# A change to a kernel

A Trainium2 kernel in raw Bass. Each change is traced through the code before it is run; then its result is given, and at the end why.

## The inputs

The reference program's inputs, by name, type and shape:

~~~text
x: float32 [2, 128, 256]
ctx_1024: float32 [2, 2048, 128]
mask_BxS2_bf1: bool [2, 2048]
L0_xattn_Wq: float32 [256, 2048]
L0_xattn_Wk: float32 [128, 1024]
L0_xattn_Wv: float32 [128, 1024]
L0_xattn_Wo: float32 [2048, 256]
L0_attn_W_in: float32 [256, 512]
L0_attn_conv_w: float32 [256, 256, 4]
L0_attn_conv_b: float32 [256]
L0_attn_W_x: float32 [256, 160]
L0_attn_W_dt: float32 [128, 256]
L0_attn_b_dt: float32 [256]
L0_attn_A_log: float32 [256, 16]
L0_attn_D: float32 [256]
L0_attn_W_out: float32 [256, 256]
L0_ffn_w1: float32 [1024, 256]
L0_ffn_w2: float32 [256, 1024]
L1_xattn_Wq: float32 [256, 256]
L1_xattn_bq: float32 [256]
L1_xattn_Wk: float32 [128, 256]
L1_xattn_bk: float32 [256]
L1_xattn_Wv: float32 [128, 256]
L1_xattn_bv: float32 [256]
L1_xattn_Wkv_dca: float32 [128, 512]
L1_xattn_bkv_dca: float32 [512]
L1_xattn_qn_w: float32 [16]
L1_xattn_qn_b: float32 [16]
L1_xattn_kn_w: float32 [16]
L1_xattn_kn_b: float32 [16]
L1_xattn_kn_dca_w: float32 [16]
L1_xattn_kn_dca_b: float32 [16]
L1_xattn_Wo: float32 [256, 256]
L1_xattn_bo: float32 [256]
L1_attn_qkv: float32 [256, 768]
L1_attn_o_proj: float32 [256, 256]
L1_attn_gamma: float32 [256]
L1_attn_beta: float32 [256]
L1_ffn_gate_W_packed: int32 [2048, 128]
L1_ffn_gate_scales: float32 [2048, 8]
L1_ffn_up_W_packed: int32 [2048, 128]
L1_ffn_up_scales: float32 [2048, 8]
L1_ffn_down_W_packed: int32 [256, 1024]
L1_ffn_down_scales: float32 [256, 64]
L2_xattn_Wq: float32 [256, 2048]
L2_xattn_Wk: float32 [128, 1024]
L2_xattn_Wv: float32 [128, 1024]
L2_xattn_Wo: float32 [2048, 256]
L2_attn_q_w: float32 [256, 256]
L2_attn_q_b: float32 [256]
L2_attn_k_w: float32 [256, 256]
L2_attn_k_b: float32 [256]
L2_attn_v_w: float32 [256, 256]
L2_attn_v_b: float32 [256]
L2_attn_o_w: float32 [256, 256]
L2_attn_o_b: float32 [256]
L2_attn_q_norm_gamma: float32 [16]
L2_attn_q_norm_beta: float32 [16]
L2_attn_k_norm_gamma: float32 [16]
L2_attn_k_norm_beta: float32 [16]
L2_ffn_norm_w: float32 [256]
L2_ffn_router_w: float32 [32, 256]
L2_ffn_w1: float32 [32, 256, 256]
L2_ffn_w2: float32 [32, 128, 256]
L2_ffn_sg: float32 [256, 256]
L2_ffn_su: float32 [256, 256]
L2_ffn_sd: float32 [256, 256]
L3_xattn_Wq: float32 [256, 2048]
L3_xattn_Wk: float32 [128, 1024]
L3_xattn_Wv: float32 [128, 1024]
L3_xattn_Wo: float32 [2048, 256]
L3_attn_in_proj_w: float32 [1288, 256]
L3_attn_out_proj_w: float32 [256, 512]
L3_attn_D: float32 [8]
L3_attn_dt_bias: float32 [8]
L3_attn_A_log: float32 [8]
L3_attn_bnorm_w: float32 [128]
L3_attn_cnorm_w: float32 [128]
L3_attn_ln_w: float32 [256]
L3_attn_ln_b: float32 [256]
L3_ffn_gate_w: float32 [8, 256]
L3_ffn_w13: float32 [8, 512, 256]
L3_ffn_w2: float32 [8, 256, 256]
L3_ffn_sw1: float32 [256, 256]
L3_ffn_sw2: float32 [256, 256]
L3_ffn_sw3: float32 [256, 256]
L3_ffn_expert_bias: float32 [8]
~~~

## The kernel

This version passes the check below. Parts that the changes do not touch are left out, as marked.

~~~python
from collections import namedtuple
from contextlib import ExitStack
import numpy as np
import concourse.bass as bass
from concourse import mybir
from concourse.alu_op_type import AluOpType as ALU
ACT = mybir.ActivationFunctionType
AX_X = mybir.AxisListType.X
F32 = mybir.dt.float32
BF16 = mybir.dt.bfloat16
F16 = mybir.dt.float16
I32 = mybir.dt.int32
U8 = mybir.dt.uint8
P = 128
B = 2
D = 256
DC = D // P
T = B * P
# ... lines 19 to 42 left out
def begin(nc, stack, dram):
# ... lines 44 to 48 left out
    k.xn = sb("xn", [P, B, D])
    k.xnT = sb("xnT", [P, DC, T])
    k.ident = sb("ident", [P, P])
# ... lines 52 to 62 left out
    k.mv = sb("mv", [P, B, 2])
    k.std = sb("std", [P, 2, B])
    k.rstd = sb("rstd", [P, 2, B])
# ... lines 66 to 68 left out
    k.ps = stack.enter_context(nc.psum_tensor("ps", [P, 8, 512], F32))
# ... lines 70 to 81 left out
    k.ln = k.xt = 0
    return k
def moments(k, dve, chain, x):
    for b in range(B):
        last = k.nc.vector.bn_stats(k.stats[:, b, :], x[:, b, :])
    chain(last)
    for b in range(B):
        last = k.nc.vector.bn_aggr(k.mv[:, b, :], k.stats[:, b, :])
    chain(last)
def ln_vector(k, dve, x, out, eps, n):
    nc, g = k.nc, k.g
    chain = Chain(dve, g.dve_chain, k.dve_n)
    moments(k, dve, chain, x)
    nc.vector.tensor_scalar(k.rstd[:, 0, :], k.mv[:, :, 1], eps, None, ALU.add).then_inc(g.var_ready, 1)
# ... lines 96 to 104 stand in the diff
    k.nc.scalar.activation(k.std[:, 0, :], k.rstd[:, 0, :], ACT.Sqrt, bias=k.zero[:]).then_inc(k.g.std_ready, 1)
def ln_twice_vector(k, dve, x, once, twice, eps, n):
# ... lines 107 to 109 left out
    nc.vector.tensor_scalar(k.rstd[:, 0, :], k.mv[:, :, 1], eps, None, ALU.add)
    nc.vector.tensor_scalar(k.rstd[:, 1, :], k.mv[:, :, 1], 1.0 + eps, eps * eps, ALU.mult, ALU.add)\
        .then_inc(g.var_ready, 1)
    dve.wait_ge(g.std_ready, n + 1)
    chain(nc.vector.reciprocal(k.rstd[:], k.std[:]))
    for out, which in ((twice, 1), (once, 0)):
# ... lines 116 to 124 stand in the diff
    act.wait_ge(k.g.var_ready, n + 1)
    k.nc.scalar.activation(k.std[:], k.rstd[:], ACT.Sqrt, bias=k.zero[:]).then_inc(k.g.std_ready, 1)
def keep_busy(k, bank, count, data=None):
# ... lines 128 to 143 stand in the diff
    for name in names:
        src = k.dram[name]
        n = src.shape[1]
        dst = k.arena[slot][:, at:at + n]
        if src.dtype != F32:
            dst = dst.bitcast(src.dtype)
        if dst.dtype == I32:
            sp.dma_start(dst, src).then_inc(k.g.codes_loaded, 16)
        elif src.shape[0] == 8:
            sp.dma_start(dst[0:8, 0:MLP], src[:, 0:MLP]).then_inc(k.g.scale_rows, 16)
            for a in range(8):
                sp.dma_start(dst[16 * a:16 * a + 16, MLP:], src[a, MLP:].partition_broadcast(16)).then_inc(sem, 16)
                k.w_count[slot] += 16
        else:
            sp.dma_start(dst, src[0].partition_broadcast(P) if src.shape[0] == 1 else src).then_inc(sem, 16)
# ... lines 159 to 169 left out
    at, out = 0, []
# ... lines 171 to 199 left out
def xattn_layer(k, name, slot, loaded, stage_loads):
    nc, g = k.nc, k.g
    n = k.ln
    ps = k.ps
# ... lines 204 to 208 left out
    with ExitStack() as stack:
# ... lines 210 to 257 left out
        with nc.Block() as block:
# ... lines 259 to 306 left out
            def _(pe):
# ... lines 308 to 316 stand in the diff
                    elif first:
# ... lines 318 to 322 left out
                    for h in range(2):
                        for c in range(DC):
                            last = nc.tensor.matmul(PREP[:, h * T:(h + 1) * T], wq[j][:, h, c, :], k.xnT[:, c, :],
# ... lines 326 to 440 left out
                out_last(1)
# ... lines 442 to 448 stand in the diff
                    nc.scalar.copy(qT[:].rearrange("p h t -> p (h t)"), PREP).then_inc(s.qT_ready, 1)
# ... lines 450 to 461 left out
                def p_high(i, u, half, early):
                    at = slice(half * CTX // 2, (half + 1) * CTX // 2)
# ... lines 464 to 472 left out
                def values_copy(i, h, early):
# ... lines 474 to 476 left out
                    nc.scalar.copy(oh[:], TAIL[h % 2]).then_inc(s.oh_ready, 1)
                def last_copy(part, half):
                    act.wait_ge(s.last_psum, 2 * part + half + 1)
                    act.wait_ge(s.mixed, XH * B - 2)
                    nc.scalar.copy(pt[:, 1, part, half * KT // 2:(half + 1) * KT // 2, :], TURNED[2 * part + half])\
                        .then_inc((s.last_hi, s.last_lo1)[part], 1)
                if opening:
                    act.wait_ge(g.keys_loaded1, 16)
                    nc.scalar.copy(k.ctxT[:, 0, 1, :], raw_context(k, 1)[0]).then_inc(g.keys_high1, 1)
# ... lines 486 to 492 left out
                def values_copy_last(b):
# ... lines 494 to 496 left out
                    nc.scalar.copy(oh[:, at], TAIL[1 - b][:, at]).then_inc(s.oh_ready, 1)
# ... lines 498 to 520 left out
                if opening:
                    for b, (landed, done) in enumerate(((g.values_loaded0, g.values_high0), (g.values_loaded1, g.values_high1))):
                        act.wait_ge(landed, 16)
                        nc.scalar.copy(rows_of(0, b), raw_context(k, b)[1]).then_inc(done, 1)
# ... lines 525 to 542 left out
            def _(pool):
                if opening:
                    constants_pool(k, pool)
                    for b, done in enumerate((g.values_high0, g.values_high1)):
                        pool.wait_ge(done, 1)
                        for half in range(2):
                            at = slice(half * CTX // 2, (half + 1) * CTX // 2)
                            nc.gpsimd.tensor_tensor(rows_of(1, b)[:, at], raw_context(k, b)[1][:, at], rows_of(0, b)[:, at],
                                                    ALU.subtract).then_inc(g.values_low, 1)
# ... lines 552 to 554 left out
            def _(dve):
# ... lines 556 to 567 left out
                def q_low(i, j):
                    dve.wait_ge(s.qk_high, 2 * i + j + 1)
                    nc.vector.scalar_tensor_tensor(qk[:, j, 1, :, :].rearrange("p h t -> p (h t)"), PREP, QUP,
                                                   qk[:, j, 0, :, :].rearrange("p h t -> p (h t)"),
                                                   ALU.mult, ALU.subtract).then_inc(s.qk_ready, 1)
# ... lines 573 to 594 left out
                def p_low(i, u, half, early):
# ... lines 596 to 599 left out
                    nc.vector.scalar_tensor_tensor(pp[:, u % 2, 1, at], sm[:, u % 2, at], rr[:, u % 2:u % 2 + 1],
                                                   pp[:, u % 2, 0, at], ALU.mult, ALU.subtract).then_inc(s.p_low, 1)
# ... lines 602 to 621 left out
                def keys_low(b, half, high):
                    at = slice(half * CTX // 2, (half + 1) * CTX // 2)
                    dve.wait_ge((g.keys_high0, g.keys_high1)[b], high)
                    nc.vector.tensor_tensor(k.ctxT[:, 1, b, at], raw_context(k, b)[0][:, at], k.ctxT[:, 0, b, at],
                                            ALU.subtract).then_inc((g.keys_low0, g.keys_low1)[b], 1)
# ... lines 627 to 677 left out
def mamba_layer(k, name, slot, loaded, stage_loads):
    nc, g, ps, n = k.nc, k.g, k.ps, k.ln
# ... lines 680 to 685 left out
    with ExitStack() as stack:
# ... lines 687 to 715 left out
        with nc.Block() as block:
            @block.sync
            def _(sp):
                stage_loads(sp)
            @block.gpsimd
# ... lines 721 to 727 stand in the diff
                    pool.wait_ge(s.three_ready, i + 1)
                nc.gpsimd.tensor_copy(sel, three[:].rearrange("p (n o) -> p n o", o=1)
# ... lines 730 to 736 left out
                nc.gpsimd.tensor_tensor(split[64:96, 0, :], rest[64:96, :], split[64:96, 1, :], ALU.subtract)                    .then_inc(s.bc_split, 1)
            @block.tensor
# ... lines 739 to 747 stand in the diff
                            last = nc.tensor.matmul(ps[:, m // 2, (m % 2) * T:(m % 2 + 1) * T],
                                                    w_in[:, c, m * P:(m + 1) * P], k.xnT[:, c, :],
# ... lines 750 to 777 left out
                def spread(bank, first, sem):
# ... lines 779 to 804 left out
                for b in range(B):
                    for c in range(DC):
                        nc.tensor.matmul(ps[:, 4 + b, c * P:(c + 1) * P], xs[:, c, b * P:(b + 1) * P], k.ident[:],
                                         start=(c == 0), stop=False, skip_group_check=True)
                for i, (first, end) in enumerate(LAST_STATES):
# ... lines 810 to 819 left out
                                     start=False, stop=True, skip_group_check=True).then_inc(s.out_psum, 1)
# ... lines 821 to 827 stand in the diff
                wait_weights(k, act, slot, loaded)
                act.wait_ge(s.xz_psum, 1)
                act.wait_ge(s.pad_zero, 1)
                for c in range(DC):
                    last = nc.scalar.copy(xcp[:, c, :, MK - 1:],
# ... lines 833 to 839 left out
                nc.scalar.copy(dr, ps[:, 3, 0:T]).then_inc(s.dr_ready, 1)
# ... lines 841 to 854 left out
                nc.scalar.copy(flat(sr[:]), ps[:, 1, :]).then_inc(s.gate_ready, 1)
# ... lines 856 to 871 left out
            def _(dve):
# ... lines 873 to 881 left out
                nc.vector.tensor_tensor(rest, ps[0:COPIES, 4, 0:T], split[:, 0, :], ALU.subtract).then_inc(s.bc_high, 1)
# ... lines 883 to 958 left out
def bit_layer(k, name, slot, loaded, stage_loads):
    nc, g, ps, n = k.nc, k.g, k.ps, k.ln
# ... lines 961 to 963 left out
    with ExitStack() as stack:
# ... lines 965 to 982 left out
        with nc.Block() as block:
# ... lines 984 to 1023 left out
            def _(act):
# ... lines 1025 to 1036 left out
                nc.scalar.copy(flat(xqT[:]), psb[:, 1, 0:DC * T]).then_inc(s.xqT_ready, 1)
# ... lines 1038 to 1046 left out
                for b in range(B):
                    act.wait_ge(s.hqT_psum, b + 1)
                    for half in range(2):
                        at = slice(half * FC // 2, (half + 1) * FC // 2)
                        nc.scalar.copy(hqT[:, at, b * P:(b + 1) * P], c3(psb[:, 6 + b, 0:FH], FC)[:, at, :])\
                            .then_inc(s.hqT_ready, 1)
            @block.vector
            def _(dve):
                nc.vector.memset(magic[:, 0:1], MAGIC)
                nc.vector.memset(magic[:, 1:2], -MAGIC)
                ln_vector(k, dve, k.x, k.xn, LN_EPS, n)
# ... lines 1058 to 1061 left out
                def act_scale(j, b, src):
                    chain(nc.vector.tensor_reduce(am[:, j, b:b + 1], src, AX_X, ALU.max, apply_absolute_value=True))
# ... lines 1064 to 1070 stand in the diff
                        .then_inc(s.xq_ready, 1)
                for b in range(B):
# ... lines 1073 to 1087 left out
def causal_layer(k, name, slot, loaded, stage_loads):
    nc, g, ps, n = k.nc, k.g, k.ps, k.ln
    qkv, wo, gamma, beta = pieces(k, slot, (DC * 3 * D, DC * D, DC, DC))
    qkv, wo = c3(qkv, DC), c3(wo, DC)
    with ExitStack() as stack:
# ... lines 1093 to 1106 left out
        with nc.Block() as block:
            @block.sync
            def _(sp):
                stage_loads(sp)
# ... lines 1111 to 1117 stand in the diff
                                                   y[:, b, c * P:(c + 1) * P], k.ident[:])
                last.then_inc(s.yT_psum, 1)
# ... lines 1120 to 1162 left out
            def _(act):
# ... lines 1164 to 1171 left out
                nc.scalar.copy(flat(qkT[:, 1, :, :]), ps[:, 2, :]).then_inc(s.q_ready, 1)
                act.wait_ge(s.v_psum, 1)
                nc.scalar.copy(flat(v[:]), ps[:, 3, :]).then_inc(s.v_ready, 1)
# ... lines 1175 to 1180 left out
                nc.scalar.copy(flat(pT[:]), ps[:, 5, 0:T]).then_inc(s.pT_ready, 1)
                act.wait_ge(s.o_psum, 1)
                nc.scalar.copy(flat(oT[:]), ps[:, 6, :]).then_inc(s.o_ready, 1)
# ... lines 1184 to 1210 left out
def fp4_layer(k, name, slot, loaded, stage_loads):
    nc, g, ps, n = k.nc, k.g, k.ps, k.ln
# ... lines 1213 to 1221 left out
    with ExitStack() as stack:
# ... lines 1223 to 1232 left out
        with nc.Block() as block:
# ... lines 1234 to 1242 left out
                                        pattern=[[-1, P]], channel_multiplier=16).then_inc(s.sel_ready, 1)
# ... lines 1244 to 1255 stand in the diff
                for q in range(NG):
# ... lines 1257 to 1260 left out
                    for gu in range(2):
                        for c in range(DC):
                            last = nc.tensor.matmul(ps[:, BANKS[q % RING], gu * T:(gu + 1) * T],
                                                    wgu[:, gu, c, at:at + D - 1:2], k.xnT[:, c, :],
# ... lines 1265 to 1275 left out
            def _(act):
# ... lines 1277 to 1280 left out
                    nc.scalar.mul(ints[:, at:at + width], low, 4097.0).then_inc(s.z_ready, 1)
# ... lines 1282 to 1288 stand in the diff
                    act.wait_ge(s.g_psum, q + 1)
# ... lines 1290 to 1294 left out
            def _(dve):
                ln_vector(k, dve, k.x, k.xn, LN_EPS, n)
# ... lines 1297 to 1342 left out
NH, HW = 16, 16
# ... lines 1344 to 1349 left out
def heads_layer(k, name, slot, loaded, stage_loads):
    nc, g, ps, n = k.nc, k.g, k.ps, k.ln
    wq, wk, wv, wo, cols, bq, bk, bv, bo = pieces(k, slot, (DC * D,) * 4 + (4,) + (D,) * 4)
    wq, wk, wv, wo = (c3(w, DC) for w in (wq, wk, wv, wo))
    GROUPS = B * NH // 4
    with ExitStack() as stack:
# ... lines 1356 to 1372 left out
        with nc.Block() as block:
            @block.sync
            def _(sp):
                stage_loads(sp)
# ... lines 1377 to 1387 stand in the diff
                                                    w[:, c, :], start=(c == 0), stop=(c == DC - 1))
                    last.then_inc(s.q_psum, 1)
                for b in range(B):
                    for c in range(DC):
                        last = nc.tensor.matmul(ps[:, 3, b * D:(b + 1) * D], k.xnT[:, c, b * P:(b + 1) * P],
                                                wv[:, c, :], start=(c == 0), stop=(c == DC - 1))
                last.then_inc(s.v_psum, 1)
                for b in range(B):
# ... lines 1396 to 1398 left out
                    for j in range(2):
                        for c in range(DC):
                            last = nc.tensor.transpose(ps[:, 4 + b, (j * DC + c) * P:(j * DC + c + 1) * P],
                                                       qk[:, b, j, 8 * c:8 * c + 8, :].rearrange("p h d -> p (h d)"),
                                                       k.ident[:])
# ... lines 1404 to 1438 left out
                for c in range(DC):
                    for b in range(B):
                        last = nc.tensor.transpose(ps[:, 4, c * T + b * P:c * T + (b + 1) * P],
                                                   of[:, b, c * P:(c + 1) * P], k.ident[:])
# ... lines 1443 to 1449 left out
                last.then_inc(s.out_psum, 1)
# ... lines 1451 to 1457 stand in the diff
                                         bias=k.zero[:]).then_inc(s.sq_ready, 1)
# ... lines 1459 to 1461 left out
                def queries(b):
                    act.wait_ge(s.qkT_psum, b + 1)
                    nc.scalar.activation(flat(qT[:, b, :, :]), ps[:, 4 + b, 0:DC * P], ACT.Identity,
                                         bias=cols[:, 2:3], scale=cols[:, 0:1]).then_inc(s.qT_ready, 1)
# ... lines 1466 to 1474 left out
                for u in range(GROUPS):
# ... lines 1476 to 1481 left out
                    nc.scalar.copy(flat(pT[:, u % 2, :, :]), ps[:, 1 + u % 2, :]).then_inc(s.pT_ready, 1)
# ... lines 1483 to 1490 left out
                nc.scalar.copy(flat(oT[:]), ps[:, 4, :]).then_inc(s.oT_ready, 1)
            @block.vector
            def _(dve):
# ... lines 1494 to 1496 left out
                nc.vector.tensor_scalar(hs[:, 0, :], k.hm[:, 0:8], cols[:, 1:2], None, ALU.mult).then_inc(s.h_ready, 1)
                nc.vector.tensor_scalar(hs[:, 1, :], k.hm[:, 0:8], cols[:, 3:4], None, ALU.mult).then_inc(s.h_ready, 1)
                def both(b):
                    return qk[:, b, :, :, :].rearrange("p j h d -> p (j h) d")
                for b in range(B):
# ... lines 1502 to 1509 left out
                    nc.vector.tensor_tensor(both(b), both(b), per_head(mean), ALU.subtract).then_inc(s.sub_ready, 1)
# ... lines 1511 to 1528 left out
                def centre(u):
# ... lines 1530 to 1534 left out
                    nc.vector.tensor_tensor(p[:, u % 2, :, :], sc,
                                            mx[:, u, :].rearrange("p (h a) -> p h a", a=1).broadcast_to([P, 4, P]),
                                            ALU.subtract).then_inc(s.p_cent, 1)
# ... lines 1538 to 1559 left out
def moe_layer(k, name, slot, loaded, stage_loads):
    nc, g, ps, n = k.nc, k.g, k.ps, k.ln
# ... lines 1562 to 1564 left out
    with ExitStack() as stack:
# ... lines 1566 to 1597 left out
        with nc.Block() as block:
# ... lines 1599 to 1609 left out
            def _(pe):
# ... lines 1611 to 1623 left out
                last.then_inc(s.l_psum, 1)
# ... lines 1625 to 1654 left out
            def _(act):
# ... lines 1656 to 1670 left out
                def act_high(e):
# ... lines 1672 to 1674 left out
                    nc.scalar.copy(ap[:, e % 3, 0, :], av[:, e % 3, :]).then_inc(s.a_high, 1)
# ... lines 1676 to 1684 left out
                nc.scalar.copy(flat(hT[:]), ps[:, 0, :]).then_inc(s.hT_ready, 1)
                nc.scalar.copy(flat(hTp[:, 0, :, :]), ps[:, 0, :]).then_inc(s.hT_high, 1)
# ... lines 1687 to 1696 left out
            def _(pool):
                def w2_low(e):
                    pool.wait_ge(s.w2_scaled, e + 1)
                    nc.gpsimd.tensor_tensor(parts[:, e % DEEP, 1, UP:], w2s[:, e % 2, :], parts[:, e % DEEP, 0, UP:], ALU.subtract)\
# ... lines 1701 to 1703 left out
                for e in range(MALL):
                    pool.wait_ge(s.a_high, e + 1)
                    nc.gpsimd.tensor_tensor(ap[:, e % 3, 1, :], av[:, e % 3, :], ap[:, e % 3, 0, :], ALU.subtract)\
# ... lines 1707 to 1709 left out
            @block.vector
            def _(dve):
# ... lines 1712 to 1718 stand in the diff
                                                   parts[:, e % DEEP, 0, 0:UP], ALU.mult, ALU.subtract)\
                        .then_inc(s.w_low, 1)
                for b in range(B):
                    last = nc.vector.tensor_tensor_reduce(h[:, b, :], k.xn[:, b, :], k.xn[:, b, :], 1.0, 0.0,
# ... lines 1723 to 1727 left out
                for b in range(B):
                    last = nc.vector.scalar_tensor_tensor(h[:, b, :], k.xn[:, b, :], ms[:, b:b + 1], norm_w,
# ... lines 1730 to 1733 left out
                nc.vector.tensor_tensor(flat(hTp[:, 1, :, :]), ps[:, 0, :], flat(hTp[:, 0, :, :]), ALU.subtract)\
# ... lines 1735 to 1737 left out
                dve.wait_ge(s.l_psum, 1)
                lg = ps[:, 1, 0:B * ME].rearrange("p (b e) -> p b e", b=B)
                chain(nc.vector.tensor_reduce(mx[:], lg, AX_X, ALU.max))
                nc.vector.tensor_tensor(sc[:], lg, mx[:].rearrange("p (b a) -> p b a", a=1).broadcast_to([P, B, ME]),
                                        ALU.subtract).then_inc(s.l_cent, 1)
                nc.vector.tensor_tensor(k.x[:], k.x[:], k.xn[:], ALU.add).then_inc(s.x_started, 1)
# ... lines 1744 to 1802 left out
LAST = 16
# ... lines 1804 to 1815 left out
def fine_xattn_layer(k, name, slot, loaded, stage_loads):
    nc, g, ps, n = k.nc, k.g, k.ps, k.ln
    wq, wkv, wdca, wo, cols, bq, bkv, bdca, bo, qnw, qnb, knw, knb = pieces(
# ... lines 1819 to 1825 left out
    with ExitStack() as stack:
# ... lines 1827 to 1865 left out
        dst = sb("dst", [B * LAST, 2, NH])
# ... lines 1867 to 1879 left out
        part = sb("part", [P, 4, HW])
# ... lines 1881 to 1885 left out
        def banks(gi):
# ... lines 1887 to 1889 left out
        with nc.Block() as block:
# ... lines 1891 to 1910 left out
            def _(pool):
# ... lines 1912 to 1936 left out
                for gi in range(GROUPS):
# ... lines 1938 to 1945 left out
                    nc.gpsimd.tensor_tensor(mine[:, :, 1, :], knf[:, gi % 2, :, :, :].rearrange("p t h d -> p (t h) d"),
                                            high, ALU.subtract).then_inc(s.k_low, 1)
# ... lines 1948 to 1967 left out
            def s_task(task):
                quarter, pair, which = task // 4, task // 2 % 2, task % 2
# ... lines 1970 to 1972 left out
            def _(pe):
# ... lines 1974 to 1988 left out
                def scores(first, end):
                    for task in range(first, end):
                        G, at, pair, which, bank = s_task(task)
# ... lines 1992 to 2037 left out
                def turn_mixed(G, bank):
                    pe.wait_ge(s.o_copied, G + 1)
                    nc.tensor.transpose(ps[:, bank, 0:P], osb[:], k.ident[:]).then_inc(s.o_psum, 1)
                def turn_out(G, b, cs, bank):
                    pe.wait_ge(s.o_ready, G + 1)
                    for c in cs:
                        last = nc.tensor.transpose(ps[:, bank, c * P:(c + 1) * P], o[:, b, c * P:(c + 1) * P], k.ident[:])
# ... lines 2045 to 2052 left out
                pe.wait_ge(s.b_ready, 1)
                pe.wait_ge(s.set, 1)
# ... lines 2055 to 2061 stand in the diff
                        pe.wait_ge(s.dT_ready, 1)
                        pe.wait_ge(s.q_turned, 16)
                        for p in range(2):
                            pe.wait_ge(turned[p], 16 * GROUPS // 4)
                    if gi >= EARLY:
                        scores(3 * (gi - EARLY), 3 * (gi - EARLY) + 3)
# ... lines 2068 to 2074 stand in the diff
                                                        wq[:, c, :], start=(c == 0), stop=(c == DC - 1))
                        last.then_inc(s.q_psum, 1)
# ... lines 2077 to 2079 left out
                    if gi == 2:
                        pe.wait_ge(s.w_low, 2)
                        pe.wait_ge(s.set, 2)
                        for a, (cp, wpart) in enumerate(PARTS):
# ... lines 2084 to 2086 left out
                    if gi == 7:
                        pe.wait_ge(s.dn_ready, 1)
                        for c in range(DC):
                            last = nc.tensor.transpose(ps[:, 5, c * B * LAST:(c + 1) * B * LAST],
                                                       kvd[:, 0, 8 * c:8 * c + 8, :].rearrange("p h d -> p (h d)"),
                                                       k.ident[0:B * LAST, 0:B * LAST])
# ... lines 2093 to 2174 left out
            def _(act):
# ... lines 2176 to 2178 left out
                def keys_high(gi):
# ... lines 2180 to 2182 left out
                    nc.scalar.copy(kstack[:, gi % 2, :, :, 0, :], knf[:, gi % 2, :, :, :]).then_inc(s.k_high, 1)
                for gi in range(GROUPS):
# ... lines 2185 to 2187 left out
                    nc.scalar.activation(sqt[:, gi % 2, :, :, :], banks(gi)[:, :, :, 0:HW], ACT.Square,
                                         bias=k.zero[:]).then_inc(s.sq_ready, 1)
                    nc.scalar.mul(v_heads[:, FGR * gi:FGR * gi + FGR, :, 0:HW], banks(gi)[:, :, :, HW:], 1.0 / QUP)\
                        .then_inc(s.v_ready, 1)
                    act.wait_ge(s.var_ready, gi + 1)
                    nc.scalar.activation(kst[:, gi % 2, :], kst[:, gi % 2, :], ACT.Sqrt, bias=eps[:, 0:1],
# ... lines 2194 to 2200 stand in the diff
                        act.wait_ge(s.q_centred, 1)
                        nc.scalar.activation(qsq, q.rearrange("p b h d -> p (b h) d"), ACT.Square, bias=k.zero[:])\
# ... lines 2203 to 2210 left out
                    if gi == 5:
                        act.wait_ge(s.dvar, 1)
                        nc.scalar.activation(dst[:, 1, :], dst[:, 1, :], ACT.Sqrt, bias=eps[0:B * LAST, 1:2], scale=1.0 / HW)\
                            .then_inc(s.dstd, 1)
                    if gi == 8:
                        act.wait_ge(s.q2_ready, 1)
                        act.wait_ge(s.set, 3)
                        nc.scalar.copy(qstack[:, :, 0, :], q2).then_inc(s.q_high, 1)
                    if gi == 9:
                        act.wait_ge(s.dT_psum, 1)
                        nc.scalar.activation(kdT[:].rearrange("p c b y -> p (c b y)"), ps[:, 5, 0:B * DC * LAST], ACT.Identity,
                                             bias=cols[:, 1:2], scale=cols[:, 0:1]).then_inc(s.dT_ready, 1)
                    if gi == 10:
                        act.wait_ge(s.qT_psum, 1)
                        act.wait_ge(s.b_ready, 1)
                        nc.scalar.copy(flat(qT), ps[:, 4, :]).then_inc(s.qT_ready, 1)
# ... lines 2227 to 2229 left out
                def last_turned():
                    act.wait_ge(s.dpT_psum, 1)
                    nc.scalar.copy(pdT.rearrange("p b c q -> p (b c q)"), ps[:, 3, :]).then_inc(s.dpT_ready, 1)
                def last_mixed():
                    act.wait_ge(s.do_psum, 1)
                    nc.scalar.copy(flat(o[:]), ps[:, 3, :]).then_inc(s.do_ready, 1)
# ... lines 2236 to 2247 left out
                def copy_out(which, b, cs, bank):
                    act.wait_ge(s.oT_psum, which + 1)
# ... lines 2250 to 2252 left out
                def copy_mixed(G):
# ... lines 2254 to 2256 left out
                    nc.scalar.copy(osb[:], ps[:, O_BANK[G % 2], 0:P]).then_inc(s.o_copied, 1)
# ... lines 2258 to 2282 left out
            def _(dve):
                wait_weights(k, dve, slot, loaded)
                chain = Chain(dve, g.dve_chain, k.dve_n)
                def centre(j, w):
                    chain(nc.vector.tensor_reduce(wm[:, j, :], w[:, :, 0:HW], AX_X, ALU.add))
                    chain(nc.vector.tensor_scalar(wm[:, j, :], wm[:, j, :], 1.0 / HW, None, ALU.mult))
                    nc.vector.tensor_tensor(w[:, :, 0:HW], w[:, :, 0:HW], per_head(wm[:, j, :]), ALU.subtract)\
# ... lines 2290 to 2294 left out
                nc.vector.scalar_tensor_tensor(wp[:, 1, :], wkv, QUP, wp[:, 0, :], ALU.mult, ALU.subtract)\
                    .then_inc(s.w_low, 1)
                moments(k, dve, chain, k.x)
                nc.vector.tensor_scalar(k.rstd[:, 0, :], k.mv[:, :, 1], LN_EPS, None, ALU.add).then_inc(g.var_ready, 1)
# ... lines 2299 to 2301 left out
                nc.vector.tensor_scalar(bmask, bhigh, k.ident[0:2, 1:2], None, ALU.mult).then_inc(s.b_split, 1)
                dve.wait_ge(s.b_split, 2)
                nc.vector.scalar_tensor_tensor(brow, bkv[0:2, :], QUP, bmask, ALU.mult, ALU.subtract)\
                    .then_inc(s.b_ready, 1)
# ... lines 2306 to 2314 stand in the diff
                                            .rearrange("p t h d -> p (t h) d"), AX_X, ALU.add).then_inc(s.var_ready, 1)
                def scale(gi):
# ... lines 2317 to 2320 left out
                    for t in range(FGR):
                        last = nc.vector.tensor_tensor(knf[:, gi % 2, t, :, :], banks(gi)[:, t, :, 0:HW],
# ... lines 2323 to 2330 left out
                def beside(gi):
# ... lines 2332 to 2336 left out
                    elif gi == 2:
# ... lines 2338 to 2341 left out
                        nc.vector.tensor_tensor(qf, qf, per_head(mean), ALU.subtract).then_inc(s.q_centred, 1)
                    elif gi == 3:
# ... lines 2344 to 2348 left out
                        nc.vector.tensor_tensor(kd, kd, per_head(dst[:, 0, :]), ALU.subtract).then_inc(s.d_centred, 1)
# ... lines 2350 to 2352 left out
                    elif gi == 5:
                        dve.wait_ge(s.d_squared, 1)
                        nc.vector.tensor_reduce(dst[:, 1, :], dsq, AX_X, ALU.add).then_inc(s.dvar, 1)
# ... lines 2356 to 2359 left out
                    elif gi == 6:
                        dve.wait_ge(s.dstd, 1)
                        chain(nc.vector.reciprocal(dst[:, 1, :], dst[:, 1, :]))
                        nc.vector.tensor_tensor(kd, kd, per_head(dst[:, 1, :]), ALU.mult).then_inc(s.dn_ready, 1)
# ... lines 2364 to 2382 left out
                    elif gi == 14:
# ... lines 2384 to 2386 left out
                        nc.vector.tensor_tensor(pd, sc, per_head(dmx[:]), ALU.subtract).then_inc(s.dcent, 1)
# ... lines 2388 to 2392 left out
                def maxima(first, end):
                    for task in range(first, end):
                        G, at, pair, which, bank = s_task(task)
# ... lines 2396 to 2449 left out
def ssd_layer(k, name, slot, loaded, stage_loads):
    nc, g, ps, n = k.nc, k.g, k.ps, k.ln
# ... lines 2452 to 2455 left out
    with ExitStack() as stack:
# ... lines 2457 to 2484 left out
        XT = [ps[:, bank, :].rearrange("p (f t) -> p f t", f=2) for bank in (7, 0)]
        Y = [c3(ps[:, 5 + b, :], FC) for b in range(B)]
        with nc.Block() as block:
# ... lines 2488 to 2490 left out
                turn_experts(k, sp, 1 - slot)
# ... lines 2492 to 2498 stand in the diff
                                                   u[:, b, c * P:(c + 1) * P], k.ident[:])
# ... lines 2500 to 2564 left out
            def _(act):
# ... lines 2566 to 2576 left out
                for b in range(B):
                    act.wait_ge(s.x_psum, b + 1)
                    nc.scalar.copy(xv[:, b, :], ps[:, 3 + b, :]).then_inc(s.x_ready, 1)
# ... lines 2580 to 2678 left out
FE, FTOP = 8, 2
# ... lines 2680 to 2700 left out
    at = SPARE + (e - 1 if e < 4 else e - 4) * WE // 2
# ... lines 2702 to 2734 left out
        last = nc.vector.tensor_tensor(y[j], y[j], r[j], ALU.subtract)
# ... lines 2736 to 2740 left out
def experts_pool(k, pool, w, first):
# ... lines 2742 to 2744 left out
    for e in range(first, first + FE // 2):
# ... lines 2746 to 2759 left out
        shared = e % 4 == 3
# ... lines 2761 to 2779 left out
def fp8_layer(k, name, slot, loaded, stage_loads):
    nc, g, ps, n = k.nc, k.g, k.ps, k.ln
    sw1, sw3, sw2, gate_w, ebias = pieces(k, slot, (DC * D,) * 3 + (DC * FE, FE))
    sw1, sw3, sw2, gate_w = (c3(w, DC) for w in (sw1, sw3, sw2, gate_w))
    wT = k.turned.rearrange("p e (r c) q -> p e r c q", c=DC)
    with ExitStack() as stack:
        def sb(nm, shape, dt=F32):
            return stack.enter_context(nc.sbuf_tensor(f"{name}_{nm}", shape, dt))
        s = semaphores(nc, stack, name, "l_psum l_sig m_ready diag_ready sgu_psum ssilu sh_ready shT_psum shT_ready "
# ... lines 2789 to 2822 left out
        with nc.Block() as block:
            @block.sync
            def _(sp):
                stage_loads(sp)
# ... lines 2827 to 2847 stand in the diff
                        pe.wait_ge(s.pieces_act, 24 + (i - 25) // 2 + (i - 25) % 2)
# ... lines 2849 to 2911 left out
                    down(j, 1)
# ... lines 2913 to 2919 stand in the diff
                def diagonals(j):
# ... lines 2921 to 2926 left out
                act.wait_ge(s.sgu_psum, 1)
                nc.scalar.activation(flat(silu[:, 0, :, :]), ps[:, 4, :], ACT.Silu, bias=k.zero[:]).then_inc(s.ssilu, 1)
                def copy_piece(i):
                    act.wait_ge(s.pieces, i + 1)
                    nc.scalar.copy(piece_to(i), piece_bank(i)).then_inc(s.pieces_act, 1)
# ... lines 2932 to 2941 left out
                nc.scalar.copy(flat(hT[:]), ps[:, 7, :]).then_inc(s.shT_ready, 1)
# ... lines 2943 to 2950 left out
                        copy_piece(i)
# ... lines 2952 to 2958 stand in the diff
                    return ap.rearrange("p b (n k) -> p b n k", k=BLK)
# ... lines 2960 to 2967 left out
                def rounded(out, j):
# ... lines 2969 to 2972 left out
                    chain(nc.vector.tensor_tensor(yf, yf, rf, ALU.subtract))
                    return nc.vector.scalar_tensor_tensor(blocks(out), blocks(y[:]), -E4M3_TOP, each(ex[:, j, :, :]),
                                                          ALU.max, ALU.mult)
                nc.vector.tensor_reduce(xmax[:], blocks(k.xn[:]), AX_X, ALU.max, apply_absolute_value=True)
# ... lines 2977 to 3058 left out
    at = ARENA - 2 * B * CTX + b * CTX
# ... lines 3060 to 3062 left out
def setup_block(k):
    nc, g = k.nc, k.g
    with nc.Block() as block:
# ... lines 3066 to 3072 left out
        def _(pool):
            nc.gpsimd.memset(k.ident[:], 0.0).then_inc(g.const_zero, 1)
# ... lines 3075 to 3080 left out
            nc.gpsimd.tensor_copy(k.identh[:], k.ident[:]).then_inc(g.const_copied, 1)
            pool.wait_ge(g.const_copied, 1)
            pool.wait_ge(g.const_ones, 2)
def constants_pool(k, pool):
# ... lines 3085 to 3089 left out
    nc.gpsimd.tensor_copy(k.identb[:], k.ident[:]).then_inc(g.const_copied, 1)
# ... lines 3091 to 3129 left out
        for at, (build, name, _) in enumerate(plan):
# ... lines 3131 to 3147 left out
def lay_out(a):
# ... lines 3149 to 3175 left out
    both = [np.concatenate([rows(w1[e]), w2[e]], axis=1) for e in range(ME)]
# ... lines 3177 to 3191 left out
    cols = [np.tile(L("L1_xattn_" + w), 8).reshape(P, 1) for w in ("kn_dca_w", "kn_dca_b")]
# ... lines 3193 to 3198 left out
def kernel(**inputs):
# ... lines 3200 to 3204 left out
    for n, a in laid.items():
        a = np.ascontiguousarray(a)
        arrays[f"in_{n}"] = a
        dram[n] = nc.dram_tensor(f"in_{n}", a.shape, mybir.dt.from_np(a.dtype), kind="ExternalInput").ap()
# ... lines 3209 to 3212 left out
~~~

## The check

Each version is built for the chip and then run in the instruction-level simulator with its race detector on. The run must end, and the outputs must be finite and agree with the reference within bounds. A version can fail by a data race, a semaphore race, a deadlock, NaN or inf, wrong values, a read of memory that it has not written, or a refusal by the build. The simulator fills memory that was never written with NaN and refuses most reads of bytes that still belong to an earlier tile.

## Change 1, to the kernel above

~~~diff
--- before.py
+++ after.py
@@ -96,9 +96,8 @@
     dve.wait_ge(g.std_ready, n + 1)
     chain(nc.vector.reciprocal(k.rstd[:, 0, :], k.std[:, 0, :]))
     for b in range(B):
-        last = nc.vector.tensor_scalar(out[:, b, :], x[:, b, :], k.mv[:, b, 0:1], k.rstd[:, 0, b:b + 1],
-                                       ALU.subtract, ALU.mult)
-    last.then_inc(g.xn_ready, 1)
+        nc.vector.tensor_scalar(out[:, b, :], x[:, b, :], k.mv[:, b, 0:1], k.rstd[:, 0, b:b + 1],
+                                ALU.subtract, ALU.mult).then_inc(g.xn_ready, 1)
     k.dve_n = chain.n
 def ln_scalar(k, act, n):
     act.wait_ge(k.g.var_ready, n + 1)
@@ -116,9 +115,9 @@
         for b in range(B):
             last = nc.vector.tensor_scalar(out[:, b, :], x[:, b, :], k.mv[:, b, 0:1], k.rstd[:, which, b:b + 1],
                                            ALU.subtract, ALU.mult)
-        if which:
-            last.then_inc(g.xn_ready, 1)
-        else:
+            if which:
+                last.then_inc(g.xn_ready, 1)
+        if not which:
             chain(last)
     k.dve_n = chain.n
 def ln_twice_scalar(k, act, n):
@@ -128,16 +127,19 @@
     for _ in range(count):
         k.nc.tensor.matmul(k.ps[:, bank, :], k.identh[:], k.ctxT[:, 0, 0, 0:512] if data is None else data,
                            start=True, stop=True)
-def xT_tensor(k, pe, src, bank, n, cols=None):
-    pe.wait_ge(k.g.xn_ready, n + 1)
-    for c in range(DC):
-        for b in range(B):
+def xT_tensor(k, pe, src, banks, n, cols=None):
+    for b in range(B):
+        pe.wait_ge(k.g.xn_ready, B * n + b + 1)
+        for c in range(DC):
             part = src[:, b, c * P:(c + 1) * P] if cols is None else src[:, b, c:D:DC]
-            last = k.nc.tensor.transpose(k.ps[:, bank, c * T + b * P:c * T + (b + 1) * P], part, k.ident[:])
-    last.then_inc(k.g.xnT_psum, 1)
-def xT_scalar(k, act, dst, bank):
-    act.wait_ge(k.g.xnT_psum, k.xt + 1)
-    k.nc.scalar.copy(dst.rearrange("p c t -> p (c t)"), k.ps[:, bank, :]).then_inc(k.g.xnT_ready, 1)
+            last = k.nc.tensor.transpose(k.ps[:, banks[b], c * P:(c + 1) * P], part, k.ident[:])
+        last.then_inc(k.g.xnT_psum, 1)
+def xT_scalar(k, act, dst, banks):
+    for b in range(B):
+        at = slice(b * P, (b + 1) * P)
+        act.wait_ge(k.g.xnT_psum, B * k.xt + b + 1)
+        k.nc.scalar.copy(dst[:, :, at], k.ps[:, banks[b], 0:DC * P].rearrange("p (c t) -> p c t", c=DC))\
+            .then_inc(k.g.xnT_ready, 1)
 def load(k, sp, slot, names):
     sem = (k.g.w_loaded0, k.g.w_loaded1)[slot]
     at = 0
@@ -308,9 +310,9 @@
                 nc.tensor.matmul(OUT, k.ident[:], k.zeros[:], start=True, stop=True, skip_group_check=True)
                 still = k.zeros[:].bitcast(F16)[:, 0:512] if opening else None
                 keep_busy(k, 1, 3 if opening else 4, still)
-                xT_tensor(k, pe, k.xn, 0, n)
+                xT_tensor(k, pe, k.xn, (0, 2), n)
                 keep_busy(k, 1, 5, still)
-                pe.wait_ge(g.xnT_ready, k.xt + 1)
+                pe.wait_ge(g.xnT_ready, B * k.xt + B)
                 def q_project(i, j, first):
                     if first and opening:
                         pe.wait_ge((g.first_w0, g.first_w1)[j], 16)
@@ -442,7 +444,7 @@
             @block.scalar
             def _(act):
                 ln_scalar(k, act, n)
-                xT_scalar(k, act, k.xnT, 0)
+                xT_scalar(k, act, k.xnT, (0, 2))
                 nc.scalar.activation(unused[:], k.zero[:], ACT.Exp, bias=k.zero[:])
                 def q_copy(i, j):
                     act.wait_ge(s.qT_psum, 2 * i + j + 1)
@@ -721,7 +723,7 @@
             def _(pool):
                 nc.gpsimd.memset(xcp[:], 0.0).then_inc(s.pad_zero, 1)
                 pool.wait_ge(s.pad_zero, 1)
-                pool.wait_ge(g.xn_ready, n + 1)
+                pool.wait_ge(g.xn_ready, B * n + B)
                 for i in range(3):
                     nc.gpsimd.tensor_copy(three[32 * i:32 * i + 32, :], k.identb[32 * i:32 * i + 32, 32 * i:32 * i + 32])\
                         .then_inc(s.three_ready, 1)
@@ -739,9 +741,9 @@
             def _(pe):
                 for _ in range(14):
                     nc.tensor.matmul(ps[:, 5, :], k.identh[:], k.ctxT[:, 0, 0, 0:512], start=True, stop=True)
-                xT_tensor(k, pe, k.xn, 0, n)
+                xT_tensor(k, pe, k.xn, (0, 2), n)
                 wait_weights(k, pe, slot, loaded)
-                pe.wait_ge(g.xnT_ready, k.xt + 1)
+                pe.wait_ge(g.xnT_ready, B * k.xt + B)
                 def into(first, end):
                     for m in range(first, end):
                         for c in range(DC):
@@ -821,7 +823,7 @@
             @block.scalar
             def _(act):
                 ln_scalar(k, act, n)
-                xT_scalar(k, act, k.xnT, 0)
+                xT_scalar(k, act, k.xnT, (0, 2))
                 act.wait_ge(s.a_capped, 1)
                 nc.scalar.activation(A[:], A[:], ACT.Exp, bias=k.zero[:]).then_inc(s.a_exp, 1)
                 nc.scalar.activation(unused[:], k.zero[:], ACT.Silu, bias=k.zero[:])
@@ -1064,7 +1066,7 @@
                     chain(nc.vector.tensor_scalar(am[:, j, b:b + 1], am[:, j, b:b + 1], QEPS, 1.0 / 127.0,
                                                   ALU.max, ALU.mult))
                     chain(nc.vector.reciprocal(asc[:, j, b:b + 1], am[:, j, b:b + 1]))
-                dve.wait_ge(g.xn_ready, n + 1)
+                dve.wait_ge(g.xn_ready, B * n + B)
                 for b in range(B):
                     act_scale(0, b, k.xn[:, b, :])
                     quantised(nc, chain, xq[:, b, :], tmp[:, b * D:(b + 1) * D], k.xn[:, b, :], asc[:, 0, b:b + 1])\
@@ -1111,7 +1113,7 @@
             @block.tensor
             def _(pe):
                 keep_busy(k, 1, 13)
-                pe.wait_ge(g.xn_ready, n + 1)
+                pe.wait_ge(g.xn_ready, B * n + B)
                 for c in range(DC):
                     for b in range(B):
                         last = nc.tensor.transpose(ps[:, 0, c * T + b * P:c * T + (b + 1) * P],
@@ -1244,12 +1246,12 @@
             @block.tensor
             def _(pe):
                 keep_busy(k, 1, 12)
-                xT_tensor(k, pe, k.xn, 0, n, cols=True)
+                xT_tensor(k, pe, k.xn, (0, 6), n, cols=True)
                 pe.wait_ge(g.scale_rows, 16)
                 pe.wait_ge(s.sel_ready, 1)
                 for i in range(4):
                     if i == 3:
-                        pe.wait_ge(g.xnT_ready, k.xt + 1)
+                        pe.wait_ge(g.xnT_ready, B * k.xt + B)
                     nc.tensor.matmul(ps[:, SPREAD[i], :], sel[:], scales[0:8, scale_at[i]:scale_at[i] + FIRST],
                                      start=True, stop=True).then_inc(s.sc_ready, 1)
                 keep_busy(k, 1, 2)
@@ -1282,7 +1284,7 @@
                 act.wait_ge(g.codes_loaded, 16)
                 spread(0)
                 spread(1)
-                xT_scalar(k, act, k.xnT, 0)
+                xT_scalar(k, act, k.xnT, (0, 6))
                 for i in range(2, len(parts)):
                     spread(i)
                 for q in range(NG):
@@ -1377,11 +1379,11 @@
             @block.tensor
             def _(pe):
                 keep_busy(k, 1, 5)
-                xT_tensor(k, pe, k.xn, 0, n)
+                xT_tensor(k, pe, k.xn, (0, 6), n)
                 keep_busy(k, 1, 2)
                 wait_weights(k, pe, slot, loaded)
-                pe.wait_ge(g.xnT_ready, k.xt + 1)
-                for b in range(B):
+                for b in range(B):
+                    pe.wait_ge(g.xnT_ready, B * k.xt + b + 1)
                     for j, w in enumerate((wq, wk)):
                         for c in range(DC):
                             last = nc.tensor.matmul(ps[:, 1 + b, j * D:(j + 1) * D], k.xnT[:, c, b * P:(b + 1) * P],
@@ -1451,7 +1453,7 @@
             @block.scalar
             def _(act):
                 ln_scalar(k, act, n)
-                xT_scalar(k, act, k.xnT, 0)
+                xT_scalar(k, act, k.xnT, (0, 6))
                 for b in range(B):
                     act.wait_ge(s.sub_ready, b + 1)
                     nc.scalar.activation(sq[:, b, :, :], qk[:, b, :, :, :].rearrange("p j h d -> p (j h) d"), ACT.Square,
@@ -1712,7 +1714,7 @@
                 ln_vector(k, dve, k.x, k.xn, LN_EPS, n)
                 chain = Chain(dve, g.dve_chain, k.dve_n)
                 wait_weights(k, dve, slot, loaded)
-                dve.wait_ge(g.xn_ready, n + 1)
+                dve.wait_ge(g.xn_ready, B * n + B)
                 def w_low(e):
                     dve.wait_ge(s.w_high, e + 1)
                     nc.vector.scalar_tensor_tensor(parts[:, e % DEEP, 1, 0:UP], ring[:, e % RING, 0:UP], QUP,
@@ -2055,7 +2057,7 @@
                 offsets(0)
                 offsets(1)
                 keep_busy(k, 7, 5)
-                xT_tensor(k, pe, k.xn, 4, n)
+                xT_tensor(k, pe, k.xn, (4, 7), n)
                 for gi in range(GROUPS):
                     if gi == EARLY:
                         pe.wait_ge(s.qT_ready, 1)
@@ -2068,7 +2070,7 @@
                     else:
                         keep_busy(k, 6, 3)
                     if gi == 1:
-                        pe.wait_ge(g.xnT_ready, k.xt + 1)
+                        pe.wait_ge(g.xnT_ready, B * k.xt + B)
                         for b in range(B):
                             for c in range(DC):
                                 last = nc.tensor.matmul(ps[:, 7, b * D:(b + 1) * D], k.xnT[:, c, b * P:(b + 1) * P],
@@ -2194,7 +2196,7 @@
                                          scale=1.0 / HW)\
                         .then_inc(s.std_ready, 1)
                     if gi == 0:
-                        xT_scalar(k, act, k.xnT, 4)
+                        xT_scalar(k, act, k.xnT, (4, 7))
                     else:
                         keys_high(gi - 1)
                     if gi == 3:
@@ -2306,9 +2308,8 @@
                 dve.wait_ge(g.std_ready, n + 1)
                 chain(nc.vector.reciprocal(k.rstd[:, 0, :], k.std[:, 0, :]))
                 for b in range(B):
-                    last = nc.vector.tensor_scalar(k.xn[:, b, :], k.x[:, b, :], k.mv[:, b, 0:1], k.rstd[:, 0, b:b + 1],
-                                                   ALU.subtract, ALU.mult)
-                last.then_inc(g.xn_ready, 1)
+                    nc.vector.tensor_scalar(k.xn[:, b, :], k.x[:, b, :], k.mv[:, b, 0:1], k.rstd[:, 0, b:b + 1],
+                                            ALU.subtract, ALU.mult).then_inc(g.xn_ready, 1)
                 def variance(gi):
                     dve.wait_ge(s.sq_ready, gi + 1)
                     nc.vector.tensor_reduce(kst[:, gi % 2, :], sqt[:, gi % 2, :, :, :]
@@ -2492,7 +2493,7 @@
             @block.tensor
             def _(pe):
                 keep_busy(k, 7, 13)
-                pe.wait_ge(g.xn_ready, n + 1)
+                pe.wait_ge(g.xn_ready, B * n + B)
                 for c in range(DC):
                     for b in range(B):
                         last = nc.tensor.transpose(ps[:, 0, c * T + b * P:c * T + (b + 1) * P],
@@ -2827,21 +2828,27 @@
             @block.tensor
             def _(pe):
                 keep_busy(k, 7, 5)
-                xT_tensor(k, pe, k.xn, 0, n)
+                xT_tensor(k, pe, k.xn, (0, 2), n)
                 keep_busy(k, 7, 3)
                 wait_weights(k, pe, slot, loaded)
-                pe.wait_ge(g.xnT_ready, k.xt + 1)
-                for b in range(B):
+                def gates(b):
                     for c in range(DC):
                         last = nc.tensor.matmul(ps[:, 1, b * FE:(b + 1) * FE], k.xnT[:, c, b * P:(b + 1) * P],
                                                 gate_w[:, c, :], start=(c == 0), stop=(c == DC - 1))
-                last.then_inc(s.l_psum, 1)
-                for j, sw in enumerate((sw1, sw3)):
-                    for b in range(B):
-                        for c in range(DC):
-                            last = nc.tensor.matmul(ps[:, 4 + j, b * D:(b + 1) * D], k.xnT[:, c, b * P:(b + 1) * P],
-                                                    sw[:, c, :], start=(c == 0), stop=(c == DC - 1))
-                last.then_inc(s.sgu_psum, 1)
+                    return last
+                def shared(j, b):
+                    for c in range(DC):
+                        last = nc.tensor.matmul(ps[:, 4 + j, b * D:(b + 1) * D], k.xnT[:, c, b * P:(b + 1) * P],
+                                                (sw1, sw3)[j][:, c, :], start=(c == 0), stop=(c == DC - 1))
+                    return last
+                pe.wait_ge(g.xnT_ready, B * k.xt + 1)
+                gates(0)
+                shared(0, 0)
+                pe.wait_ge(g.xnT_ready, B * k.xt + B)
+                gates(1).then_inc(s.l_psum, 1)
+                shared(0, 1)
+                shared(1, 0)
+                shared(1, 1).then_inc(s.sgu_psum, 1)
                 def spread(i, q):
                     j, b, c, half = piece_of(i)
                     if i >= 27:
@@ -2913,7 +2920,7 @@
             @block.scalar
             def _(act):
                 ln_scalar(k, act, n)
-                xT_scalar(k, act, k.xnT, 0)
+                xT_scalar(k, act, k.xnT, (0, 2))
                 act.wait_ge(s.l_psum, 1)
                 nc.scalar.activation(sc[:].rearrange("p b e -> p (b e)"), ps[:, 1, 0:B * FE], ACT.Sigmoid,
                                      bias=k.zero[:]).then_inc(s.l_sig, 1)
@@ -2952,7 +2959,7 @@
             @block.vector
             def _(dve):
                 ln_vector(k, dve, k.x, k.xn, LN_EPS, n)
-                dve.wait_ge(g.xn_ready, n + 1)
+                dve.wait_ge(g.xn_ready, B * n + B)
                 chain = Chain(dve, g.dve_chain, k.dve_n)
                 wait_weights(k, dve, slot, loaded)
                 def blocks(ap):
~~~

### Trace

1. Hunks in order.
- `ln_vector`: each of the two normalising instructions increments `g.xn_ready`, giving 2 per layer norm.
- `ln_twice_vector`: two increments when `which` is 1; `chain(last)` when it is 0.
- `xT_tensor` / `xT_scalar`: one bank per batch, `banks[b]`, columns 0:256. `xnT_psum` and `xnT_ready` each count 2 per use.
- xattn: banks (0, 2), wait `B * k.xt + B`.
- mamba: pool wait `B * n + B`, banks (0, 2), PE wait.
- bit, causal, moe, ssd: only the `xn_ready` threshold changes.
- fp4: banks (0, 6), wait at `i == 3`. heads: banks (0, 6), wait moved inside the `b` loop.
- fine_xattn: banks (4, 7), wait at `gi == 1`, two increments in its inline layer norm.
- fp8: banks (0, 2), `gates` and `shared` split by batch, DVE wait.

2. `xn_ready` by number. With n = 0, DVE takes it to 1 after `out[:, 0, :]` and to 2 after `out[:, 1, :]`. PE waits for `B * n + b + 1`, which is 1, then 2. With n = 1 the start is 2 and the waits are 3 and 4. With n = 7 the start is 14 and the waits are 15 and 16. Full waits use `B * n + B`, that is 2, 4, 16. Does any kind of layer norm still add only 1? `ln_vector`, the inline one in fine_xattn and the `which` branch each add 2, so the base 2n holds across mixed layers. `var_ready` and `std_ready` keep one increment and `n + 1`.

3. `ln_twice_vector`. The loop is `((twice, 1), (once, 0))`. For which = 1, b = 0 and b = 1 each run `last.then_inc(g.xn_ready, 1)` on their own instruction. For which = 0, `last` carries no other increment when `chain(last)` takes it after the loop. No instruction gets two completion increments and the chain count is unchanged.

4. Can different increments meet a wait for 2n + 1? The increments come from one engine, VectorE, which the Trainium skill (TensorE page) describes as strict FIFO. Each is attached to the producing instruction, as the PSUM page requires for a completion signal. The value 2n + 1 comes from batch 0 and 2n + 2 from batch 1. The `xnT_psum` increments are on PE, whose matmuls complete in program order, and the `xnT_ready` increments are both on ACT. The printed code has no second producer. This closes as a single ordered producer for each semaphore.

5. SBUF overlap on `xn` and `xnT`. PE may read `src[:, 0, ...]` while DVE writes `out[:, 1, :]`. In each partition these are elements 0:256 and 256:512, so they are disjoint. ACT writes `dst[:, :, at]`: for b = 0, elements 0:128 and 256:384; for b = 1, elements 128:256 and 384:512. A PE reader of batch 0 uses `k.xnT[:, c, 0:P]`, the same 0:128 and 256:384. These are also disjoint from the second copy.

6. Values and shapes. The old layout placed batch b, chunk c at `c * T + b * P`, copied flat. The new one has `c * P` in `banks[b]`, and `rearrange("p (c t) -> p c t", c=DC)` maps it to `dst[:, c, b*P:(b+1)*P]`. Source and destination are both [128, 2, 128], and every element is written. The output is SBUF and the input is fp32 PSUM, which ScalarE may read. Each transpose writes 128 fp32 columns inside one 2 KiB bank. The fp4 variant, `src[:, b, c:D:DC]`, also has 128 columns.

7. Does ACT read a bank while PE writes it? After batch 0, ACT reads `banks[0]` while PE writes `banks[1]`: 0/2, 0/6 or 4/7, always different. The surrounding `keep_busy` uses bank 1, or bank 7 in fp8. In fine_xattn, `keep_busy(k, 7, 5)` uses bank 7 before the transposes, on the same PE; nobody reads its result, so the overwrite is harmless.

8. Writes to the second bank before ACT has copied it.
- xattn: `keep_busy(k, 1, 5, still)` and then the full wait come before projections. A zero matmul goes into `OUT` before the transposes. If `OUT` were bank 2, its later accumulation could be spoiled; its definition is in a left-out part, so the printed lines show no such clash.
- mamba: the full wait precedes `into`, which writes `m // 2`.
- heads: b = 0 writes bank 1. At b = 1 the wait for `B * k.xt + 2` follows both copies, so bank 2 and later banks, 6 included, are safe.
- fp8: before the full wait only banks 1 and 4 are written; ACT reads 0 and 2.
- fine_xattn: the write `ps[:, 7, b * D:...]` at `gi == 1` follows the full wait. `offsets(0)` and `offsets(1)` cannot keep live data in bank 7, since the old `keep_busy(k, 7, 5)` followed them there. The middle of the `gi == 0` body is left out; its visible filler uses bank 6.

9. fp4: `SPREAD[0]` to `SPREAD[2]` are written before the wait at `i == 3`. Is one of them 6? The table is left out. The printed lines show only that the fourth is held back; they establish no conflict with bank 6.

10. fp8 order. `gates(0)` is a closed group in bank 1, columns 0:8; `shared(0, 0)` is closed in bank 4, columns 0:256. `gates(1)` starts in bank 1 and clears written bits, but not data, so finished columns 0:8 survive. `shared(0, 1)` does likewise to bank 4. `shared(1, 0)` and `shared(1, 1)` fill bank 5. No two groups are open together. `l_psum` is on the last gate matmul, and in-order PE completion covers `gates(0)`. `sgu_psum` is on the last of the four shared groups. Both still add 1. Weights are awaited before the first matmul.

11. Deadlock check. In heads, PE's b = 0 work needs ACT's first copy; ACT needs only `xnT_psum`, already issued by PE, and `sub_ready` waits come after both copies. In fp8, ACT's `l_psum` wait follows both copies and PE's full wait needs just those. In fine_xattn, ACT at gi = 0 waits for `s.var_ready` before `xT_scalar`; DVE reaches `variance` after both `xn` instructions. PE does not wait on `xnT_ready` until `gi == 1`. No cycle appears. With k.xt = 3 the waits are 7 and 8, matching three earlier uses that left 6.

12. Threshold-only hunks. The mamba pool, bit DVE, causal PE, moe DVE, ssd PE and fp8 DVE all wait for `B * n + B`, the count after both instructions, so reads of either batch are covered. Unprinted waits cannot be judged.

13. Weighing. Counts, layouts and group order all close. The riskiest new access is PE reading batch 0 of `xnT` in heads and fp8 while ACT writes batch 1. It is closed by `pe.wait_ge(g.xnT_ready, B * k.xt + b + 1)` in heads and `B * k.xt + 1` in fp8, together with disjoint columns. The remaining risk is the unprinted bank tables (`OUT`, `SPREAD`). The forecast is that the check passes.

Verdict before the run: it passes the check (chance of passing: 86 in 100).

### Result

The version passed the check.

## Why change 1 passed

A near version failed with a data race:

~~~text
PsumBankConflict: PSUM bank conflict (core 0): Activation READ(ps) and the earlier PE WRITE(ps) both use PSUM bank 0, partitions 0-31, and nothing orders them: the earlier instruction is PE instruction #8 and engine Activation is only synchronized with PE instructions through #6.
Prior Instruction I-307 :  PE Matmult out=[dt.float32@ps_set+384:[[4096, 128], [1, 128]]] in=[dt.float32@ident_set:[[128, 128], [1, 128]], dt.float32@xn_set+384:[[512, 128], [1, 128]]] start_tensor_calc=True stop_tensor_calc=True is_transpose=True tile_size=(128, 128) tile_position=(0, 0)  update:S[g_xnT_psum]++1
[cut]
~~~

From that version to this one (the hunks that bear on the fault; 10 others are left out):

~~~diff
--- before.py
+++ after.py
@@ -128,16 +128,16 @@
         k.nc.tensor.matmul(k.ps[:, bank, :], k.identh[:], k.ctxT[:, 0, 0, 0:512] if data is None else data,
                            start=True, stop=True)
-def xT_tensor(k, pe, src, bank, n, cols=None):
+def xT_tensor(k, pe, src, banks, n, cols=None):
     for b in range(B):
         pe.wait_ge(k.g.xn_ready, B * n + b + 1)
         for c in range(DC):
             part = src[:, b, c * P:(c + 1) * P] if cols is None else src[:, b, c:D:DC]
-            last = k.nc.tensor.transpose(k.ps[:, bank, c * T + b * P:c * T + (b + 1) * P], part, k.ident[:])
+            last = k.nc.tensor.transpose(k.ps[:, banks[b], c * P:(c + 1) * P], part, k.ident[:])
         last.then_inc(k.g.xnT_psum, 1)
-def xT_scalar(k, act, dst, bank):
+def xT_scalar(k, act, dst, banks):
     for b in range(B):
         at = slice(b * P, (b + 1) * P)
         act.wait_ge(k.g.xnT_psum, B * k.xt + b + 1)
-        k.nc.scalar.copy(dst[:, :, at], k.ps[:, bank, :].rearrange("p (c t) -> p c t", c=DC)[:, :, at])\
+        k.nc.scalar.copy(dst[:, :, at], k.ps[:, banks[b], 0:DC * P].rearrange("p (c t) -> p c t", c=DC))\
             .then_inc(k.g.xnT_ready, 1)
 def load(k, sp, slot, names):
@@ -311,5 +311,5 @@
                 still = k.zeros[:].bitcast(F16)[:, 0:512] if opening else None
                 keep_busy(k, 1, 3 if opening else 4, still)
-                xT_tensor(k, pe, k.xn, 0, n)
+                xT_tensor(k, pe, k.xn, (0, 2), n)
                 keep_busy(k, 1, 5, still)
                 pe.wait_ge(g.xnT_ready, B * k.xt + B)
@@ -445,5 +445,5 @@
             def _(act):
                 ln_scalar(k, act, n)
-                xT_scalar(k, act, k.xnT, 0)
+                xT_scalar(k, act, k.xnT, (0, 2))
                 nc.scalar.activation(unused[:], k.zero[:], ACT.Exp, bias=k.zero[:])
                 def q_copy(i, j):
~~~

The easiest break is the per-batch handoff in PSUM. ScalarE starts copying batch 0 at `act.wait_ge(k.g.xnT_psum, B * k.xt + b + 1)` with b = 0, while PE may still transpose batch 1. `k.ps[:, banks[b], c * P:(c + 1) * P]` and `k.ps[:, banks[b], 0:DC * P]` keep the two in different banks, for example (0, 2).

The near version kept one `bank`. Its message names PE #8, writing `ps_set+384` from `xn_set+384`. With b = 1, c = 1, `c * T + b * P` is 256 + 128 = 384, so this is batch 1's last transpose. Activation was synchronized only through #6, likely batch 0's last transpose, since each batch has two. The read is therefore likely the b = 0 copy, in the xattn layer by the instruction count. Its columns were disjoint from batch 1's, yet the bank was shared.

The deciding rule is in the message (same bank, partitions 0-31, nothing orders them) and in the Trainium skill's PSUM page: PE and ScalarE must not touch one bank and quadrant together, whatever the columns. In the kernel before change 1, the single increment after all four transposes ordered the whole bank before the only copy.

On a chip. No chip run of this version is shown, and a pass in the simulator leaves that open.

The trace in hindsight. The forecast was right. Step 7 decided it: ACT reads `banks[0]` while PE writes `banks[1]`, "always different". Step 8 is false where it says of fp8 "only banks 1 and 4 are written" before the full wait: `keep_busy(k, 7, 3)` also writes bank 7, so three banks are written between the transposes and that wait. That does no harm, as ACT reads banks 0 and 2. Step 13 named the `xnT` read as riskiest; the near version's run shows that the bank shared by PE and ACT was the nearer danger. Steps 8 and 9 left `OUT`, `SPREAD` and part of the `gi == 0` body open, all left out; the pass settles them for the simulator only. The statement in step 7 that nobody reads the bank 7 filler rested on unseen lines.

To carry over. When one semaphore step over a PSUM tile is split into per-batch steps between PE and ScalarE, check that the part still being written and the part already being read lie in different banks; disjoint columns of one bank and quadrant are not enough.
